# A change to a kernel

A Trainium2 kernel in raw Bass. Each change is traced through the code before it is run; then its result is given, and at the end why.

## The inputs

From the reference program:

~~~python
kernel_name = 'mk_audio_tower_d1_tok_aud1d256_r4_f6013a'
~~~

The reference program's inputs, by name, type and shape:

~~~text
x: float32 [16, 4000]
L0_attn_Wq: float32 [64, 512]
L0_attn_Wk: float32 [64, 512]
L0_attn_Wv: float32 [64, 512]
L0_attn_Wo: float32 [512, 64]
L0_ffn_sW1: float32 [64, 64]
L0_ffn_sb1: float32 [64]
L0_ffn_sW2: float32 [64, 128]
L0_ffn_sb2: float32 [128]
L0_ffn_sW3: float32 [128, 64]
L0_ffn_sb3: float32 [64]
L0_ffn_eW1: float32 [4, 64, 128]
L0_ffn_eb1: float32 [4, 128]
L0_ffn_eW2: float32 [4, 128, 64]
L0_ffn_eb2: float32 [4, 64]
L0_ffn_eW3: float32 [4, 64, 64]
L0_ffn_eb3: float32 [4, 64]
L0_ffn_gW: float32 [64, 4]
L0_ffn_gb: float32 [4]
~~~

## The kernel

This version passes the check below. Parts that the changes do not touch are left out, as marked.

~~~python
from contextlib import ExitStack
import numpy as np
import concourse.bass as bass
from concourse import mybir
ALU = mybir.AluOpType
ACT = mybir.ActivationFunctionType
F32 = mybir.dt.float32
F16 = mybir.dt.float16
I32 = mybir.dt.int32
AX_X = mybir.AxisListType.X
NB, NS = 16, 4000
UP, WIN = 4, 64
HOP = WIN // UP
NW = (UP * (NS - 1) + 1 - WIN) // WIN + 1
P = (NW + 1) // 2
TAP = 2 * HOP + 3
TAPS, TAPS0 = 36, 64
NBIN = WIN // 2 + 1
F, H, E = WIN, 8, 4
R = F // 2
NG = NB // 2
TB = 2 * P
TG = 2 * TB
QSCALE = 64.0
SCORE_SCALE = float(F) ** 0.5 / QSCALE
ALPHA, BETA = 0.12, 0.9
PARTS = ((0, 0, 2), (1, 0, 3), (0, 1, 4), (1, 1, 5), (2, None, 6), (3, None, 6))
EPS = 1e-5
STAGE = 512
OUT_BANK, LAST_BANK = 6, (7, 3)
def columns(sizes):
    at, out = 0, {}
    for name, n in sizes:
        out[name] = (at, at + n)
        at += n
    return out, at
CF, NCF = columns([("interp", 128), ("dft", 128), ("fold4", 128), ("minus_low", 1)])
CH, NCH = columns([("ident", 128), ("spread", 4 * 128)])
WA, NWA = columns([("q", H * F), ("k", H * F), ("v", H * F), ("o", H * F)])
WF, NWF = columns([("w1", E * 128 + F), ("gate", E), ("w2", E * F), ("w2s", 128), ("w3", 3 * F),
                   ("b1", E + 1), ("b2", 3), ("gb", E), ("b3", 2 * F)])
NV = 4 * E + 2
KV = 72
TAP_COLS = (slice(0, 4 * P), slice(4 * P, 8 * P), slice(8 * P, NB * P))
# ... lines 45 to 56 left out
        at = CF["dft"][0] + c * WIN
# ... lines 58 to 81 left out
def build(nc, x, cf_in, ch_in, wa_in, wf_in, out, y_dram):
    with ExitStack() as ctx:
        def sb(name, shape, dt=F32):
            return ctx.enter_context(nc.sbuf_tensor(name, shape, dt))
        def sem(name):
            return ctx.enter_context(nc.semaphore(name))
# ... lines 88 to 115 left out
        XT = sb("XT", [128, 3, TG], F16)
        YP = sb("YP", [128, 2, 2, 2, TG], F16)
        YS = sb("YS", [128, 3, H, TG], F16)
        probs = sb("probs", [P, 3, 4, TB])
        ZS = sb("ZS", [128, 2, 2, TG])
        h2 = sb("h2", [P, NB * 2, F])
        ln = sb("ln", [P, 4, F])
        lnsq = sb("lnsq", [P, 4, F])
        lnst = sb("lnst", [P, 6, 4])
        x2 = sb("x2", [P, 4, F])
        x2s = sb("x2s", [P, 2, 4, 2 * F], F16)
        X2T = sb("X2T", [128, NG, TG], F16)
        w1h = sb("w1h", [128, E * 128 + F + E], F16)
        w1l = sb("w1l", [128, E * 128 + F + E], F16)
        wg = sb("wg", [128, 2, E], F16)
        b3h = sb("b3h", [KV, 2 * F], F16)
        b3s = sb("b3s", [KV, 2 * F], F16)
        gt = sb("gt", [P, 5, NB, E])
        gs = sb("gs", [P, 8, NB])
        w16 = sb("w16", [P, NB, KV], F16)
        WT = sb("WT", [KV, NB, P], F16)
        H2r = sb("H2r", [128, 2, 2, TG])
        res = sb("res", [P, 2, 2, 2, F])
        ps = ctx.enter_context(nc.psum_tensor("ps", [128, 8, 512], F32))
        def half_bank(n, rows, tiles):
            return ps[0:rows, n, :].bitcast(F16)[:, 0:tiles * 128].rearrange("p (t n) -> p t n", t=tiles)
        ident16 = ch[:, slice(*CH["ident"])]
# ... lines 143 to 145 left out
        w16_set = sem("w16_set")
# ... lines 147 to 157 left out
        y_out = [[sem(f"y_out{i}_{k}") for k in range(2)] for i in range(2)]
        y_in = [[sem(f"y_in{i}_{k}") for k in range(2)] for i in range(3)]
        yd_mm, yd_hi, yd_lo = (sem(s) for s in ("yd_mm", "yd_hi", "yd_lo"))
        s_mm, s_act, z_mm, z_cp = (sem(s) for s in ("s_mm", "s_act", "z_mm", "z_cp"))
        ao_mm, h2_done = (sem(s) for s in ("ao_mm", "h2_done"))
        mirrored, packed = sem("mirrored"), sem("packed")
        ln_dve, ln_pool, x2s_done, x2t_mm, x2t_cp = (sem(s) for s in ("ln_dve", "ln_pool", "x2s_done", "x2t_mm", "x2t_cp"))
        w1_split, gate_mm, gate_dve, gate_act, b3_hi = (
            sem(s) for s in ("w1_split", "gate_mm", "gate_dve", "gate_act", "b3_hi"))
        route_done, wt_mm, wt_cp = (sem(s) for s in ("route_done", "wt_mm", "wt_cp"))
        l1_mm, l1_act, l1_dve, l2_mm, l2_act = (sem(s) for s in ("l1_mm", "l1_act", "l1_dve", "l2_mm", "l2_act"))
        wb_mm, mix_done, l3_mm, res_done = (
            sem(s) for s in ("wb_mm", "mix_done", "l3_mm", "res_done"))
# ... lines 171 to 174 left out
        def columns_of(b):
            return slice(0, TG) if b is None else slice(b * TB, (b + 1) * TB)
        unit_of = [(bb, half) for half in range(2) for bb in range(2)]
        def spread_bank(g, k):
            return 2 if (g, k) == (NG - 1, 1) else 5
        def shared_banks(g):
            return (0, 1) if g == NG - 1 else (3, 4)
        def y_bank(g, k):
            return 7 if g == 1 or (g, k) == (2, 1) else 6
        def stage_read(eng, g, k):
            eng.wait_ge(y_in[g % 3][k], sum(32 if n < 3 else 64 for n in range(g % 3, g + 1, 3) if n))
        @block.sync
        def _(sp):
            for i, cols in enumerate(TAP_COLS):
                if i == 1:
                    sp.wait_ge(pad_set, 2)
# ... lines 191 to 198 left out
            def send(g, k):
                if g < 3:
                    for hl, ready in enumerate((y_hi, y_lo)):
                        sp.wait_ge(ready, 2 * g + k - 1)
                        sp.dma_start(y_dram[g - 1][hl, k], YP[:, g % 2, hl, k, :]).then_inc(y_part_out[g - 1][k][hl], 16)
                    return
                sp.wait_ge(y_lo, 2 * g + k - 1)
                sp.dma_start(y_dram[g - 1][:, k, :, 0:TG].rearrange("h p n -> p h n"),
                             YP[:, g % 2, :, k, :]).then_inc(y_out[g % 2][k], 16)
# ... lines 208 to 247 left out
        def _(pe):
            mm = nc.tensor.matmul
            def keep_warm(count):
                for _ in range(count):
                    mm(ps[:, 0, :].rearrange("p (a n) -> p a n", a=4), warm[:],
                       warm[:].unsqueeze(1).broadcast_to([128, 4, 128]), start=True, stop=True)
# ... lines 254 to 301 left out
            def x_transpose(g):
# ... lines 303 to 307 left out
                if g >= 1:
                    pe.wait_ge(xt_cp, g)
                if g in (2, 3):
                    pe.wait_ge(y_lo, 2 * g - 2)
                if g >= 4:
                    pe.wait_ge(h2_done, g - 3)
                if g >= 5:
                    pe.wait_ge(x2t_cp, g - 4)
                xt = half_bank(7 if g else 1, 128, 4)
                for i in range(4):
                    for c in range(4):
                        f0 = R // 2 * (c % 2)
                        t = nc.tensor.transpose(xt[R * c:R * c + R, i, 0:P],
                                                xs[:, 4 * g + i, f0:f0 + R // 2, :].rearrange("p f r -> p (f r)"),
                                                ident16[0:P, 0:P])
                t.then_inc(xt_mm, 1)
            def y_project(g, k):
# ... lines 325 to 334 left out
                for i in range(4):
                    last = mm(ps[R * i:R * i + R, y_bank(g, k), 0:TG], scoreP[:, k, 8 * i:8 * i + 8, :].rearrange("p f m -> p (f m)"), XT[:, g % 3, :],
                              start=True, stop=True)
                last.then_inc(y_mm, 1)
            def y_part(i):
                p, b, bank = PARTS[i]
                cols = columns_of(b)
                if i == 0:
                    pe.wait_ge(xt_cp, 1)
                    pe.wait_ge(wprod_lo, 1)
                    pe.wait_ge(wout_cp, 1)
                if i == 5:
                    pe.wait_ge(yd_lo, 5)
                slot = 4 * (p % 2) + 2 * (p // 2)
                mm(ps[:, bank, cols], scoreW[:, slot:slot + 2].rearrange("p h f r -> p (h f r)"), XT[:, 0, cols],
                   start=True, stop=True).then_inc(yd_mm, 1)
            def scores(n):
# ... lines 352 to 357 left out
                if g == 0:
                    key = (2 * bb + cj) * P
                    for i in range(2):
                        pair = 2 * half + i
                        pe.wait_ge(yd_lo, (5 if half else 3 if bb else 1) + i)
                        for hl in range(2):
                            for j in range(2):
                                last = mm(ps[0:P, 2 * (n % 2) + j, i * TB:(i + 1) * TB],
                                          XT[F * j:F * j + F, 0, key:key + P],
                                          YS[F * j:F * j + F, 0, 2 * pair + hl, bb * TB:(bb + 1) * TB],
                                          start=(hl == 0), stop=(hl == 1))
                    last.then_inc(s_mm, 1)
                    return
                for j in range(2):
                    for c in range(4):
                        k0, k1 = R * c, min(R * c + R, P)
                        last = mm(ps[k0:k1, 2 * (n % 2) + j, 0:TG].rearrange("p (h n) -> p h n", h=2),
                                  XT[:, g % 3, (2 * bb + cj) * P + k0:(2 * bb + cj) * P + k1],
                                  YS[:, g % 3, 4 * half + 2 * j:4 * half + 2 * j + 2, bb * TB:(bb + 1) * TB],
                                  start=True, stop=True)
                last.then_inc(s_mm, 1)
            def mix(n):
                g, t = divmod(n, 8)
                u, cj = t // 2, t % 2
                bb, half = unit_of[u]
                keys = P - cj
                pe.wait_ge(s_act, n + 1)
                if cj == 0 and 4 * g + u >= 2:
                    pe.wait_ge(z_cp, 4 * g + u - 1)
                if n in (0, 2):
                    pe.wait_ge(yd_lo, 3 + n // 2)
                for hh in range(4):
                    last = mm(ps[R * hh:R * hh + R, 4 + bb, half * TB:(half + 1) * TB],
                              xn[0:keys, 4 * g + 2 * bb + cj, :], probs[0:keys, n % 3, hh, :],
                              start=(cj == 0), stop=(cj == 1))
                last.then_inc(z_mm, 1)
            def attn_out(g):
                pe.wait_ge(z_cp, 4 * g + 4)
                for t in range(4):
                    for half in range(2):
                        for c in range(4):
                            q0, q1 = R * c, min(R * c + R, P)
                            last = mm(ps[q0:q1, 7, t * F:(t + 1) * F], ZS[:, g % 2, half, t * P + q0:t * P + q1],
                                      outW[:, half, :], start=(half == 0), stop=(half == 1))
                last.then_inc(ao_mm, 1)
            def x2_transpose(g):
                pe.wait_ge(x2s_done, g + 1)
                pe.wait_ge(h2_done, min(g + 2, NG))
                if g == NG - 1:
                    pe.wait_ge(x2t_cp, g)
                xt = half_bank(7, 128, 4)
                for i in range(4):
                    for c in range(4):
                        last = nc.tensor.transpose(xt[R * c:R * c + R, i, 0:P], x2s[:, g % 2, i, R * c:R * c + R],
                                                   ident16[0:P, 0:P])
                last.then_inc(x2t_mm, 1)
            def gates(r):
                bank = 6 + r
                if r == 0:
                    pe.wait_ge(w1_split, 5)
                    pe.wait_ge(y_lo, 2 * NG - 2)
                pe.wait_ge(x2t_cp, 4 * r + 4)
                for i in range(NB):
                    row = NB * r + i
                    last = mm(ps[0:P, bank, 2 * i * E:2 * (i + 1) * E],
                              X2T[:, row // 4, (row % 4) * P:(row % 4 + 1) * P],
                              wg[:].rearrange("p k e -> p (k e)"), start=True, stop=True)
                last.then_inc(gate_mm, 1)
            def routing_T(r):
                pe.wait_ge(route_done, r + 1)
                pe.wait_ge(w16_set, 1)
                wt = half_bank(6 + r, KV, 8)
                for b in range(8):
                    last = nc.tensor.transpose(wt[:, b, 0:P], w16[:, 8 * r + b, :], ident16[0:P, 0:P])
                last.then_inc(wt_mm, 1)
            x_transpose(0)
            for i in range(4):
                y_part(i)
            x_transpose(1)
            for n in range(8 * NG):
# ... lines 438 to 455 left out
                if t == (5 if g == 1 else 4) and 1 <= g < NG - 2:
                    y_project(g + 2, 1)
                if t == (6 if g == 1 else 3) and g >= 1:
                    if g + 2 < NG:
                        pe.wait_ge(xt_cp, g + 3)
                    else:
                        pe.wait_ge(x2t_cp, g - 2)
                    attn_out(g - 1)
                if t == 7 and g >= 2:
                    x2_transpose(g - 2)
                if n == 8 * (NG - 2) + 1:
                    gates(0)
            for n in (8 * NG - 2, 8 * NG - 1):
                mix(n)
            def layer1(g, e):
                n = (E + 1) * g + e
                if n >= 3:
                    pg, pu = divmod(n - 3, E + 1)
                    if pu < 3:
                        pe.wait_ge(l1_act, 3 * pg + pu + 1)
                    else:
                        pe.wait_ge(l1_dve, 2 * pg + pu - 2)
                for k, w in enumerate((w1h, w1l)):
                    for c in range(2):
                        if e < E:
                            last = mm(ps[F * c:F * c + F, n % 3, 0:TG], w[:, e * 128 + F * c:e * 128 + F * c + F],
                                      X2T[:, g, :], start=(k == 0), stop=(k == 1))
                        else:
                            last = mm(ps[F * c:F * c + F, n % 3, 0:TB].rearrange("p (b n) -> p b n", b=2),
                                      w[:, E * 128:E * 128 + F],
                                      X2T[:, g, :].rearrange("p (b c n) -> p b c n", b=2, c=2)[:, :, c, :],
                                      start=(k == 0), stop=(k == 1))
                last.then_inc(l1_mm, 1)
            def layer2(g, k):
                if g >= 1 and k == 0:
                    pe.wait_ge(l2_act, 3 * g)
                if k < 2:
                    pe.wait_ge(l1_act, 3 * g + (2, 3)[k])
                    if k == 1:
                        pe.wait_ge(l1_dve, 2 * g + 1)
                    for j in range(2):
                        e = 2 * k + j
                        last = mm(ps[F * j:F * j + F, 3 + k, 0:TG],
                                  wf[:, WF["w2"][0] + e * F:WF["w2"][0] + (e + 1) * F], H1[:, g % 2, e, :],
                                  start=True, stop=True)
                else:
                    if g < NG - 1:
                        pe.wait_ge(l2_act, 3 * g + 2)
                    pe.wait_ge(l1_dve, 2 * g + 2)
                    for m in range(2):
                        for c in range(2):
                            at = WF["w2s"][0] + F * m
                            last = mm(ps[F * m:F * m + F, shared_banks(g)[c], 0:TB], wf[F * c:F * c + F, at:at + F],
                                      H1[F * c:F * c + F, g % 2, E, 0:TB], start=True, stop=True)
                last.then_inc(l2_mm, 1)
            def spread(g, k):
                m = 2 * g + k
# ... lines 513 to 518 left out
                for c in range(2):
                    for e in range(2):
                        at = CH["spread"][0] + (2 * k + c) * 128 + F * e
                        o = ps[F * e:F * e + F, spread_bank(g, k), 0:TG].rearrange("p (b c n) -> p b c n", b=2, c=2)[:, :, c, :]
                        last = mm(o, ch[0:KV, at:at + F], WT[:, 2 * g:2 * g + 2, :], start=True, stop=True)
                last.then_inc(wb_mm, 1)
            def layer3(g):
                pe.wait_ge(mix_done, 2 * g + 2)
# ... lines 527 to 529 left out
                for t in range(4):
# ... lines 531 to 541 left out
                    if t == 3 or (g == NG - 1 and t == 1):
                        last.then_inc(l3_mm, 1)
            pe.wait_ge(w1_split, 5)
            pe.wait_ge(s_act, 8 * NG)
            for e in range(3):
                layer1(0, e)
            pe.wait_ge(x2t_cp, NG - 2)
            attn_out(NG - 1)
            for e in range(3, E + 1):
                layer1(0, e)
            routing_T(0)
            for g in range(NG + 1):
                if g < NG:
# ... lines 555 to 587 left out
        def parts(rows):
            return xs[:, rows, :, 0], xs[:, rows, :, 1], xn[:, rows, :]
# ... lines 590 to 592 left out
            def __init__(self, eng, s):
                self.eng, self.s, self.n = eng, s, 0
            def done(self, ins):
                ins.then_inc(self.s, 1)
                self.n += 1
                return self.n
            def wait(self, n=None):
                self.eng.wait_ge(self.s, self.n if n is None else n)
        @block.vector
        def _(dve):
# ... lines 603 to 615 left out
            def wide(row, rows, n, of):
                return of[:, row, rows].unsqueeze(2).broadcast_to([P, rows.stop - rows.start, n])
            def peaks(rows):
                return mag[:, rows, NBIN:NBIN + 1].broadcast_to([P, rows.stop - rows.start, NBIN])
            def power(rows, q):
                dve.wait_ge(sq_done, q)
                dve1_at["power", rows.start] = st.done(
                    v.tensor_tensor(spec2[:, rows, 1:NBIN - 1], spec2[:, rows, 1:NBIN - 1],
                                    spec2[:, rows, NBIN:F], ALU.add))
            def over(rows):
                dve1_at["over", rows.start] = st.done(
                    v.scalar_tensor_tensor(masked[:, rows, :], peaks(rows), -ALPHA, mag[:, rows, 0:NBIN],
                                           ALU.mult, ALU.add))
            def distance(rows):
                st.wait(st.done(v.tensor_tensor(masked[:, rows, :], masked[:, rows, :], mag[:, rows, 0:NBIN], ALU.mult)))
                dve1_at["dist", rows.start] = st.done(
                    v.scalar_tensor_tensor(dist[:, rows, :], peaks(rows), -BETA, masked[:, rows, :],
                                           ALU.mult, ALU.add))
# ... lines 634 to 650 left out
            def soft_minimum(rows):
                st.wait()
                dve1_at["token", rows.start] = st.done(
                    v.tensor_tensor(tok[:, rows, 0:NBIN], masked[:, rows, :], dist[:, rows, :], ALU.subtract))
            def total(rows, of, plus=0.0):
                st.wait()
                if plus:
                    st.done(v.scalar_tensor_tensor(norm[:, 1, rows], of[:, rows, 0], -plus, of[:, rows, R],
                                                   ALU.add, ALU.add))
                else:
                    st.done(v.tensor_tensor(norm[:, 1, rows], of[:, rows, 0], of[:, rows, R], ALU.add))
                st.wait(st.done(v.tensor_reduce(norm[:, 0, rows], of[:, rows, 0:NBIN], AX_X, ALU.add)))
                st.done(v.scalar_tensor_tensor(norm[:, 2, rows], norm[:, 0, rows], 2.0, norm[:, 1, rows],
                                               ALU.mult, ALU.subtract))
            def centre(rows):
                st.wait()
                dve1_at["centred", rows.start] = st.done(
                    v.scalar_tensor_tensor(mag[:, rows, 0:NBIN], wide(2, rows, NBIN, norm), -1.0 / F,
                                           tok[:, rows, 0:NBIN], ALU.mult, ALU.add))
            def square(rows):
                st.wait()
                st.done(v.tensor_tensor(masked[:, rows, :], mag[:, rows, 0:NBIN], mag[:, rows, 0:NBIN], ALU.mult))
            def variance(rows):
                st.wait()
                dve1_at["variance", rows.start] = st.done(
                    v.tensor_scalar(norm[:, 3, rows], norm[:, 2, rows], 1.0 / F, EPS, ALU.mult, ALU.add))
# ... lines 677 to 696 left out
            def x_take(g):
                dve.wait_ge(xt_mm, g + 1)
                if g >= 3:
                    dve.wait_ge(s_mm, 8 * (g - 2))
                v.tensor_copy(XT[:, g % 3, :].rearrange("p (t n) -> p t n", t=4),
                              half_bank(7 if g else 1, 128, 4)[:, :, 0:P]).then_inc(xt_cp, 1)
            def y_cast(g, k):
                m = 2 * g + k - 2
                dve.wait_ge(y_mm, m + 1)
                if g in (3, 4):
                    dve.wait_ge(y_part_out[g - 3][k][0], 16)
                if g >= 5:
                    dve.wait_ge(y_out[g % 2][k], 16 * ((g - 3) // 2))
                v.tensor_copy(YP[:, g % 2, 0, k, :], ps[:, y_bank(g, k), 0:TG]).then_inc(y_hi, 1)
            def y_rest(g, k):
                m = 2 * g + k - 2
                dve.wait_ge(y_hi, m + 1)
                if g in (3, 4):
                    dve.wait_ge(y_part_out[g - 3][k][1], 16)
                v.tensor_tensor(YP[:, g % 2, 1, k, :], ps[:, y_bank(g, k), 0:TG], YP[:, g % 2, 0, k, :],
                                ALU.subtract).then_inc(y_lo, 1)
            def y_take(g, k):
                y_cast(g, k)
                y_rest(g, k)
            def z_take(g, u):
                bb, half = unit_of[u]
                dve.wait_ge(z_mm, 8 * g + 2 * u + 2)
                if g >= 2:
                    dve.wait_ge(ao_mm, g - 1)
                v.tensor_copy(ZS[:, g % 2, half, bb * TB:(bb + 1) * TB],
                              ps[:, 4 + bb, half * TB:(half + 1) * TB]).then_inc(z_cp, 1)
            def add_attention(g):
                rows = slice(4 * g, 4 * g + 4)
                dve.wait_ge(ao_mm, g + 1)
                dve.wait_ge(mirrored, 2)
                v.scalar_tensor_tensor(h2[:, rows, :], ps[0:P, 7, 0:4 * F].rearrange("p (t f) -> p t f", f=F), 0.0,
                                       tok[:, rows, :], ALU.max, ALU.add).then_inc(h2_done, 1)
            def centre2(g):
                rows = slice(4 * g, 4 * g + 4)
                dve.wait_ge(h2_done, g + 1)
                v.tensor_reduce(lnst[:, 0, :], h2[:, rows, :], AX_X, ALU.add).then_inc(ln_dve, 1)
                dve.wait_ge(ln_dve, 3 * g + 1)
                if g >= 1:
                    dve.wait_ge(x2s_done, g)
                v.scalar_tensor_tensor(ln[:], lnst[:, 0, :].unsqueeze(2).broadcast_to([P, 4, F]), -1.0 / F,
                                       h2[:, rows, :], ALU.mult, ALU.add).then_inc(ln_dve, 1)
            def squares2(g):
                dve.wait_ge(ln_pool, 5 * g + 1)
                v.tensor_reduce(lnst[:, 2, :], lnsq[:], AX_X, ALU.add).then_inc(ln_dve, 1)
            def x2_take(g):
                dve.wait_ge(x2t_mm, g + 1)
                v.tensor_copy(X2T[:, g, :].rearrange("p (t n) -> p t n", t=4),
                              half_bank(7, 128, 4)[:, :, 0:P]).then_inc(x2t_cp, 1)
            gst = Steps(dve, gate_dve)
            def step(ins):
                gst.wait(gst.done(ins))
            def per_token(row):
                return gs[:, row].unsqueeze(2).broadcast_to([P, NB, E])
            def gate_logits(r):
                if r:
                    dve.wait_ge(wt_mm, r)
                dve.wait_ge(gate_mm, r + 1)
                gb = wf[0:P, slice(*WF["gb"])].unsqueeze(1).broadcast_to([P, NB, E])
                step(v.tensor_reduce(gt[:, 0], ps[0:P, 6 + r, 0:2 * NB * E].rearrange("p (t k e) -> p t e k", k=2, e=E),
                                     AX_X, ALU.add))
                step(v.tensor_tensor(gt[:, 0], gt[:, 0], gb, ALU.add))
                step(v.tensor_reduce(gs[:, 0], gt[:, 0], AX_X, ALU.max))
                gst.done(v.tensor_tensor(gt[:, 0], gt[:, 0], per_token(0), ALU.subtract))
                gate_at["logits", r] = gst.n
            def gate_softmax(r):
                dve.wait_ge(gate_act, 4 * r + 2)
                step(v.reciprocal(gt[:, 2], gt[:, 2]))
                step(v.tensor_tensor(gt[:, 1], gt[:, 1], gt[:, 2], ALU.mult))
                gst.done(v.tensor_reduce(gs[:, 1], gt[:, 1], AX_X, ALU.add))
            def gate_scale(r):
                gst.wait()
                step(v.reciprocal(gs[:, 2], gs[:, 1]))
                gst.done(v.tensor_tensor(gt[:, 1], gt[:, 1], per_token(2), ALU.mult))
            def count_wins(d):
                gst.wait()
                gst.done(v.tensor_tensor(gt[:, 0, :, 0:E - d], gt[:, 0, :, 0:E - d], gt[:, 1 + d, :, 0:E - d], ALU.add))
                gst.wait()
                gst.done(v.tensor_tensor(gt[:, 0, :, d:E], gt[:, 0, :, d:E], gt[:, 1 + d, :, 0:E - d], ALU.subtract))
            def gate_wins_near(r):
                gst.wait()
                for e in range(E):
                    gst.done(v.memset(gt[:, 0, :, e], float(e)))
                for d in range(1, E):
                    gst.done(v.tensor_tensor(gt[:, 1 + d, :, 0:E - d], gt[:, 1, :, 0:E - d], gt[:, 1, :, d:E], ALU.is_ge))
                count_wins(1)
            def gate_wins_far(r):
                for d in range(2, E):
                    count_wins(d)
            def gate_gap(r):
                gst.wait()
                gst.done(v.tensor_scalar(gt[:, 2], gt[:, 0], float(E - 1), None, ALU.is_equal))
                step(v.tensor_scalar(gt[:, 3], gt[:, 0], float(E - 2), None, ALU.is_equal))
                step(v.tensor_tensor(gt[:, 4], gt[:, 2], gt[:, 3], ALU.subtract))
                step(v.tensor_tensor(gt[:, 4], gt[:, 4], gt[:, 1], ALU.mult))
                gst.done(v.tensor_reduce(gs[:, 4], gt[:, 4], AX_X, ALU.add))
                gate_at["gap", r] = gst.n
            def gate_rows(r):
                dve.wait_ge(gate_act, 4 * r + 4)
                gst.done(v.tensor_tensor(gt[:, 2], gt[:, 2], per_token(5), ALU.mult))
                step(v.tensor_tensor(gt[:, 3], gt[:, 3], per_token(6), ALU.mult))
                step(v.tensor_tensor(gt[:, 0], gt[:, 2], gt[:, 3], ALU.add))
                wv = w16[:, 8 * r:8 * r + 8, 0:2 * NV].rearrange("p b (c v) -> p b c v", c=2)
                weight = gt[:, 0].rearrange("p (b c) e -> p b c e", c=2)
                for k in (0, 2 * E):
                    gst.done(v.tensor_copy(wv[:, :, :, k:k + E], weight))
                step(v.memset(wv[:, :, :, 4 * E:NV], 1.0))
                gst.done(v.tensor_tensor(wv[:, :, :, E:2 * E], weight, wv[:, :, :, 0:E], ALU.subtract))
                v.tensor_tensor(wv[:, :, :, 3 * E:4 * E], weight, wv[:, :, :, 0:E], ALU.subtract).then_inc(route_done, 1)
            def routing_take(r):
                dve.wait_ge(wt_mm, r + 1)
                v.tensor_copy(WT[:, 8 * r:8 * r + 8, :], half_bank(6 + r, KV, 8)[:, :, 0:P]).then_inc(wt_cp, 1)
            def part_low(i):
                p, b, bank = PARTS[i]
                cols = columns_of(b)
                dve.wait_ge(yd_hi, i + 1)
                v.tensor_tensor(YS[:, 0, 2 * p + 1, cols], ps[:, bank, cols], YS[:, 0, 2 * p, cols],
                                ALU.subtract).then_inc(yd_lo, 1)
# ... lines 819 to 855 left out
            for g in range(2, NG):
# ... lines 857 to 875 left out
                if g == NG - 1:
                    gate_gap(0)
                if g == NG - 2:
                    gate_softmax(0)
                    gate_scale(0)
                z_take(g, 2)
                x2_take(g - 2)
                squares2(g - 1)
            z_take(NG - 1, 3)
            gate_rows(0)
            def relu1(g, e):
                n = (E + 1) * g + e
                dve.wait_ge(l1_mm, n + 1)
                if g >= 2:
                    dve.wait_ge(l2_mm, 3 * (g - 1))
                wide1 = TG if e < E else TB
                v.tensor_scalar(H1[:, g % 2, e, 0:wide1], ps[:, n % 3, 0:wide1],
                                wf[:, WF["b1"][0] + e:WF["b1"][0] + e + 1],
                                0.0, ALU.add, ALU.max).then_inc(l1_dve, 1)
            def weigh(g, k):
                dve.wait_ge(l2_act, 3 * g + k + 1)
                dve.wait_ge(wb_mm, 2 * g + k + 1)
                if g >= 2:
                    dve.wait_ge(l3_mm, g - 1)
                v.tensor_tensor(H2[:, g % 2, k, :], H2r[:, g % 2, k, :], ps[:, spread_bank(g, k), 0:TG], ALU.mult).then_inc(mix_done, 1)
            def finish_last(b):
                dve.wait_ge(l3_mm, NG + b)
                if b == 0:
                    dve.wait_ge(out_done[1], 32 * (NG // 2 - 1))
                rows = slice(2 * NB - 4 + 2 * b, 2 * NB - 2 + 2 * b)
                v.tensor_tensor(res[:, 1, b], ps[0:P, LAST_BANK[b], 2 * b * F:2 * (b + 1) * F].rearrange("p (t f) -> p t f", f=F),
                                h2[:, rows, :], ALU.add).then_inc(res_done, 1)
            def finish(g):
                dve.wait_ge(l3_mm, g + 1)
                if g >= 2:
                    dve.wait_ge(out_done[g % 2], 32 * (g // 2))
                v.tensor_tensor(res[:, g % 2].rearrange("p b c f -> p (b c) f"),
                                ps[0:P, OUT_BANK, 0:4 * F].rearrange("p (t f) -> p t f", f=F),
                                h2[:, 4 * g:4 * g + 4, :], ALU.add).then_inc(res_done, 1)
# ... lines 915 to 956 left out
        def _(act):
# ... lines 958 to 967 left out
            def spectrum_square(q):
                act.wait_ge(dft_mm, q + 1)
                fn(spec2[:, 8 * q:8 * q + 8, :], ps[0:P, q, :].rearrange("p (t f) -> p t f", f=F),
                   ACT.Square).then_inc(sq_done, 1)
            spectrum_square(0)
            spectrum_square(1)
            act.wait_ge(idle_set, 1)
            fn(idle[:, 1:2], idle[:, 0:1], ACT.Sqrt)
            spectrum_square(2)
            spectrum_square(3)
            act.wait_ge(dve1, dve1_at["peak"])
            fn(mag[:, first, :], spec2[:, first, 0:NBIN + 1], ACT.Sqrt).then_inc(act1, 1)
            act.wait_ge(dve1, dve1_at["power", rest.start])
            fn(mag[:, others, 0:NBIN], spec2[:, others, 0:NBIN], ACT.Sqrt).then_inc(act1, 1)
            def mask(rows):
                act.wait_ge(dve1, dve1_at["over", rows.start])
                fn(masked[:, rows, :], masked[:, rows, :], ACT.Sigmoid).then_inc(act1, 1)
            def distance_plus(rows):
                act.wait_ge(dve1, dve1_at["dist", rows.start])
                fn(dist[:, rows, :], dist[:, rows, :], ACT.Softplus).then_inc(act1, 1)
            mask(first)
            act.wait_ge(wfold_mm, 1)
            fn(wkT[:].rearrange("p a n -> p (a n)"), ps[:, 5, 0:H // 2 * R], ACT.Copy).then_inc(wk_cp, 1)
            mask(others)
            distance_plus(first)
            distance_plus(others)
            act.wait_ge(vfold_mm, 1)
            fn(wvT[:].rearrange("p h n -> p (h n)"), ps[0:F, 3, 0:H * R], ACT.Copy).then_inc(wv_cp, 1)
            act.wait_ge(wprod_mm, 1)
            fn(scoreW[:].rearrange("p (i s) f r -> p i (s f r)", i=2), ps[:, 6:8, 0:4 * F],
               ACT.Copy, scale=QSCALE).then_inc(wprod_hi, 1)
            fn(idle[:, 2:3], idle[:, 0:1], ACT.Sigmoid)
            act.wait_ge(wout_mm, 1)
            fn(outW[:].rearrange("p a f -> p (a f)"), ps[:, 2, 0:2 * F], ACT.Copy).then_inc(wout_cp, 1)
            def part_high(i):
                p, b, bank = PARTS[i]
                cols = columns_of(b)
                act.wait_ge(yd_mm, i + 1)
                fn(YS[:, 0, 2 * p, cols], ps[:, bank, cols], ACT.Copy).then_inc(yd_hi, 1)
            for i in range(4):
                part_high(i)
            def gate_sigmoids(r):
                act.wait_ge(gate_dve, gate_at["logits", r])
                fn(gt[:, 1], gt[:, 0], ACT.Sigmoid).then_inc(gate_act, 1)
                fn(gt[:, 2], gt[:, 0], ACT.Sigmoid, scale=-1.0).then_inc(gate_act, 1)
            def gap_sigmoids(r):
                act.wait_ge(gate_dve, gate_at["gap", r])
                fn(gs[:, 5], gs[:, 4], ACT.Sigmoid).then_inc(gate_act, 1)
                fn(gs[:, 6], gs[:, 4], ACT.Sigmoid, scale=-1.0).then_inc(gate_act, 1)
            for n in range(8 * NG):
                act.wait_ge(s_mm, n + 1)
                if n >= 3:
                    act.wait_ge(z_mm, n - 2)
                fn(probs[:, n % 3].rearrange("p (j h) n -> p j (h n)", j=2), ps[0:P, 2 * (n % 2):2 * (n % 2) + 2, 0:TG],
                   ACT.Sigmoid, scale=SCORE_SCALE).then_inc(s_act, 1)
                if n in (0, 2):
                    part_high(4 + n // 2)
                if n in (6, 7):
                    hl = n - 6
                    act.wait_ge((y_hi, y_lo)[hl], 3)
                    act.dma_start(y_dram[1][hl, 0], YP[:, 0, hl, 0, :]).then_inc(y_part_out[1][0][hl], 16)
                if n == 8 * (NG - 2) + 4:
                    gate_sigmoids(0)
                if n == 8 * (NG - 1) + 7:
                    gap_sigmoids(0)
            def relu1(g, e):
                n = (E + 1) * g + e
                act.wait_ge(l1_mm, n + 1)
                if g >= 2:
                    act.wait_ge(l2_mm, 3 * (g - 1))
                fn(H1[:, g % 2, e, :], ps[:, n % 3, 0:TG], ACT.Relu,
                   bias=wf[:, WF["b1"][0] + e:WF["b1"][0] + e + 1]).then_inc(l1_act, 1)
            def relu2(g, k):
                n = 3 * g + k
                act.wait_ge(l2_mm, n + 1)
                if g >= 2:
                    act.wait_ge(l3_mm, g - 1)
                if k < 2:
                    dst, src = H2r[:, g % 2, k, :], ps[:, 3 + k, 0:TG]
# ... lines 1047 to 1054 left out
            for g in range(NG):
                for k in range(3):
# ... lines 1057 to 1061 left out
                    if g == 3 and k == 1:
                        gap_sigmoids(1)
            act.wait_ge(res_done, NG + 1)
            act.dma_start(out[NB - 2:NB, NW - 1, :].rearrange("(a b) f -> a b f", a=1),
                          res[P - 1:P, 1, :, 0, :]).then_inc(out_done[1], 16)
        @block.gpsimd
        def _(pool):
            v = nc.gpsimd
            v.memset(warm[:], 0.0).then_inc(warm_set, 1)
            v.memset(tapsT[:, 8 * P:NB * P], 0.0).then_inc(pad_pool, 1)
            v.memset(half_neg[:], -0.5).then_inc(half_set, 1)
            v.memset(idle[:], 0.0).then_inc(idle_set, 1)
            v.memset(w16[:, :, 2 * NV:KV], 0.0).then_inc(w16_set, 1)
            pool.wait_ge(half_set, 1)
            def inverse_deviation(rows, of):
                pool.wait_ge(dve1, dve1_at["variance", of.start])
                v.tensor_tensor(norm[:, 4, rows], norm[:, 3, rows], half_neg[0:P, rows],
                                ALU.pow).then_inc(rstd_done, 1)
            def split_rows(g):
                rows = slice(4 * g, 4 * g + 4)
                pool.wait_ge(rstd_done, min(g + 2, 7))
                v.tensor_tensor(xn[:, rows, :], mag[:, rows, 0:R],
                                norm[:, 4, rows].unsqueeze(2).broadcast_to([P, 4, R]), ALU.mult).then_inc(xn_pool, 1)
                high, low, full = parts(rows)
                pool.wait_ge(xn_pool, 2 * g - 1)
                v.tensor_copy(high, full).then_inc(xn_pool, 1)
                pool.wait_ge(xn_pool, 2 * g)
                v.tensor_tensor(low, full, high, ALU.subtract).then_inc(xs_pool, 1)
            def norm2(g):
                pool.wait_ge(ln_dve, 3 * g + 2)
                v.tensor_tensor(lnsq[:], ln[:], ln[:], ALU.mult).then_inc(ln_pool, 1)
                pool.wait_ge(ln_dve, 3 * g + 3)
                v.tensor_scalar(lnst[:, 3, :], lnst[:, 2, :], 1.0 / F, EPS, ALU.mult, ALU.add).then_inc(ln_pool, 1)
                pool.wait_ge(ln_pool, 5 * g + 2)
                v.tensor_tensor(lnst[:, 4, :], lnst[:, 3, :], half_neg[0:P, 0:4], ALU.pow).then_inc(ln_pool, 1)
                pool.wait_ge(ln_pool, 5 * g + 3)
                v.tensor_tensor(x2[:], ln[:], lnst[:, 4, :].unsqueeze(2).broadcast_to([P, 4, F]),
                                ALU.mult).then_inc(ln_pool, 1)
                pool.wait_ge(ln_pool, 5 * g + 4)
                if g >= 2:
                    pool.wait_ge(x2t_mm, g - 1)
                v.tensor_copy(x2s[:, g % 2, :, 0:F], x2[:]).then_inc(ln_pool, 1)
                pool.wait_ge(ln_pool, 5 * g + 5)
                v.tensor_tensor(x2s[:, g % 2, :, F:2 * F], x2[:], x2s[:, g % 2, :, 0:F],
                                ALU.subtract).then_inc(x2s_done, 1)
            pool.wait_ge(dve1, dve1_at["squares", first.start])
            for g in range(2):
                rows = slice(4 * g, 4 * g + 4)
                v.tensor_tensor(norm[:, 4, rows], norm[:, 2, rows], half_neg[0:P, rows], ALU.pow).then_inc(rstd_done, 1)
            pool.wait_ge(rstd_done, 2)
            v.tensor_scalar(norm[:, 4, 4:8], norm[:, 4, 4:8], float(F) ** 0.5, None, ALU.mult).then_inc(rstd_done, 1)
            split_rows(1)
            pool.wait_ge(wprod_lo, 1)
            for k in range(2):
                v.tensor_copy(scoreP[:, k].rearrange("p f (j i) -> p i j f", i=2),
                              scoreW[:, :, :, 0].rearrange("p (i a j) f -> p i a j f", i=2, a=2)[:, :, k]).then_inc(packed, 1)
            pool.wait_ge(act1, 6)
            v.tensor_tensor(tok[:, later, 0:NBIN], masked[:, later, :], dist[:, later, :],
                            ALU.subtract).then_inc(token_pool, 1)
            def square_rows(rows):
                v.tensor_tensor(masked[:, rows, :], mag[:, rows, 0:NBIN], mag[:, rows, 0:NBIN],
                                ALU.mult).then_inc(square_pool, 1)
            pool.wait_ge(dve1, dve1_at["total", third.start])
            v.tensor_scalar(norm[:, 5, third], norm[:, 2, third], 1.0 / F, None, ALU.mult).then_inc(centre_pool, 1)
            pool.wait_ge(centre_pool, 1)
            v.tensor_tensor(mag[:, third, 0:NBIN], tok[:, third, 0:NBIN],
                            norm[:, 5, third].unsqueeze(2).broadcast_to([P, third.stop - third.start, NBIN]),
                            ALU.subtract).then_inc(centre_pool, 1)
            pool.wait_ge(centre_pool, 2)
            square_rows(third)
            inverse_deviation(slice(8, 12), third)
            split_rows(2)
            inverse_deviation(slice(12, 16), third)
            split_rows(3)
            pool.wait_ge(dve1, dve1_at["centred", later.start])
            square_rows(later)
            pool.wait_ge(token_pool, 1)
            for rows in (slice(0, 16), later):
                v.tensor_copy(tok[:, rows, NBIN:F], tok[:, rows, NBIN - 2:0:-1]).then_inc(mirrored, 1)
            inverse_deviation(slice(16, 20), later)
            split_rows(4)
            pool.wait_ge(ffn_w_in, 16)
            v.tensor_copy(w1h[:], wf[:, 0:E * 128 + F + E]).then_inc(w1_split, 1)
            pool.wait_ge(w1_split, 1)
            v.tensor_tensor(w1l[:], wf[:, 0:E * 128 + F + E], w1h[:], ALU.subtract).then_inc(w1_split, 1)
            b3 = wf[0:KV, slice(*WF["b3"])]
            v.tensor_copy(b3h[:], b3).then_inc(b3_hi, 1)
            pool.wait_ge(b3_hi, 1)
            v.tensor_scalar(b3h[:], b3h[:], cf[0:KV, slice(*CF["minus_low"])], None, ALU.mult).then_inc(b3_hi, 1)
            pool.wait_ge(b3_hi, 2)
# ... lines 1152 to 1162 left out
def stacked(*blocks):
    return np.concatenate([a for a, n in blocks for _ in range(n)], axis=0)
def kernel(**inputs):
# ... lines 1166 to 1174 left out
    def put(name, at, rows, block):
        c0 = WF[name][0] + at
        wf[rows:rows + block.shape[0], c0:c0 + block.shape[1]] = block
# ... lines 1178 to 1205 left out
    aps = [nc.dram_tensor(n, v.shape, mybir.dt.from_np(v.dtype), kind="ExternalInput").ap() for n, v in arrays.items()]
    out = nc.dram_tensor("tower_out", (NB, NW, F), F32, kind="ExternalOutput").ap()
    y_stage = [nc.dram_tensor(f"y_stage{g}", (2, 2, 128, TG if g < 3 else STAGE), F16, kind="Internal").ap()
# ... lines 1209 to 1213 left out
~~~

## The check

Each version is built for the chip and then run in the instruction-level simulator with its race detector on. The run must end, and the outputs must be finite and agree with the reference within bounds. A version can fail by a data race, a semaphore race, a deadlock, NaN or inf, wrong values, a read of memory that it has not written, or a refusal by the build. The simulator fills memory that was never written with NaN and refuses most reads of bytes that still belong to an earlier tile.

## Change 1, to the kernel above

~~~diff
--- before.py
+++ after.py
@@ -26,6 +26,7 @@
 ALPHA, BETA = 0.12, 0.9
 PARTS = ((0, 0, 2), (1, 0, 3), (0, 1, 4), (1, 1, 5), (2, None, 6), (3, None, 6))
 EPS = 1e-5
+NX = NG - 2
 STAGE = 512
 OUT_BANK, LAST_BANK = 6, (7, 3)
 def columns(sizes):
@@ -123,8 +124,8 @@
         lnsq = sb("lnsq", [P, 4, F])
         lnst = sb("lnst", [P, 6, 4])
         x2 = sb("x2", [P, 4, F])
-        x2s = sb("x2s", [P, 2, 4, 2 * F], F16)
-        X2T = sb("X2T", [128, NG, TG], F16)
+        x2s = sb("x2s", [128, 2, 4, 2 * F], F16)
+        X2T = sb("X2T", [128, NG, 4, 128], F16)
         w1h = sb("w1h", [128, E * 128 + F + E], F16)
         w1l = sb("w1l", [128, E * 128 + F + E], F16)
         wg = sb("wg", [128, 2, E], F16)
@@ -161,7 +162,9 @@
         s_mm, s_act, z_mm, z_cp = (sem(s) for s in ("s_mm", "s_act", "z_mm", "z_cp"))
         ao_mm, h2_done = (sem(s) for s in ("ao_mm", "h2_done"))
         mirrored, packed = sem("mirrored"), sem("packed")
-        ln_dve, ln_pool, x2s_done, x2t_mm, x2t_cp = (sem(s) for s in ("ln_dve", "ln_pool", "x2s_done", "x2t_mm", "x2t_cp"))
+        ln_dve, ln_pool, x2s_done, x2t_mm, x2t_cp, x2s_pad = (
+            sem(s) for s in ("ln_dve", "ln_pool", "x2s_done", "x2t_mm", "x2t_cp", "x2s_pad"))
+        x2t_in = [sem("x2t_in0"), sem("x2t_in1")]
         w1_split, gate_mm, gate_dve, gate_act, b3_hi = (
             sem(s) for s in ("w1_split", "gate_mm", "gate_dve", "gate_act", "b3_hi"))
         route_done, wt_mm, wt_cp = (sem(s) for s in ("route_done", "wt_mm", "wt_cp"))
@@ -181,6 +184,13 @@
             return (0, 1) if g == NG - 1 else (3, 4)
         def y_bank(g, k):
             return 7 if g == 1 or (g, k) == (2, 1) else 6
+        def x2_ready(eng, g):
+            if g < NX:
+                eng.wait_ge(x2t_in[g % 2], 16 * (g // 2 + 1))
+            else:
+                eng.wait_ge(x2t_cp, g - NX + 1)
+        def x2_cols(g):
+            return X2T[:, g, :, 0:P]
         def stage_read(eng, g, k):
             eng.wait_ge(y_in[g % 3][k], sum(32 if n < 3 else 64 for n in range(g % 3, g + 1, 3) if n))
         @block.sync
@@ -311,8 +321,6 @@
                     pe.wait_ge(y_lo, 2 * g - 2)
                 if g >= 4:
                     pe.wait_ge(h2_done, g - 3)
-                if g >= 5:
-                    pe.wait_ge(x2t_cp, g - 4)
                 xt = half_bank(7 if g else 1, 128, 4)
                 for i in range(4):
                     for c in range(4):
@@ -404,11 +412,11 @@
                 pe.wait_ge(x2s_done, g + 1)
                 pe.wait_ge(h2_done, min(g + 2, NG))
                 if g == NG - 1:
-                    pe.wait_ge(x2t_cp, g)
+                    pe.wait_ge(x2t_cp, 1)
                 xt = half_bank(7, 128, 4)
                 for i in range(4):
                     for c in range(4):
-                        last = nc.tensor.transpose(xt[R * c:R * c + R, i, 0:P], x2s[:, g % 2, i, R * c:R * c + R],
+                        last = nc.tensor.transpose(xt[R * c:R * c + R, i, 0:P], x2s[0:P, g % 2, i, R * c:R * c + R],
                                                    ident16[0:P, 0:P])
                 last.then_inc(x2t_mm, 1)
             def gates(r):
@@ -416,11 +424,13 @@
                 if r == 0:
                     pe.wait_ge(w1_split, 5)
                     pe.wait_ge(y_lo, 2 * NG - 2)
-                pe.wait_ge(x2t_cp, 4 * r + 4)
+                x2_ready(pe, NX - 1 if r else 3)
+                if r:
+                    x2_ready(pe, NG - 1)
                 for i in range(NB):
                     row = NB * r + i
                     last = mm(ps[0:P, bank, 2 * i * E:2 * (i + 1) * E],
-                              X2T[:, row // 4, (row % 4) * P:(row % 4 + 1) * P],
+                              X2T[:, row // 4, row % 4, 0:P],
                               wg[:].rearrange("p k e -> p (k e)"), start=True, stop=True)
                 last.then_inc(gate_mm, 1)
             def routing_T(r):
@@ -459,16 +469,16 @@
                     if g + 2 < NG:
                         pe.wait_ge(xt_cp, g + 3)
                     else:
-                        pe.wait_ge(x2t_cp, g - 2)
+                        pe.wait_ge(h2_done, g - 1)
                     attn_out(g - 1)
-                if t == 7 and g >= 2:
-                    x2_transpose(g - 2)
-                if n == 8 * (NG - 2) + 1:
+                if n == 8 * (NG - 2) + 3:
                     gates(0)
             for n in (8 * NG - 2, 8 * NG - 1):
                 mix(n)
             def layer1(g, e):
                 n = (E + 1) * g + e
+                if e == 0:
+                    x2_ready(pe, g)
                 if n >= 3:
                     pg, pu = divmod(n - 3, E + 1)
                     if pu < 3:
@@ -478,12 +488,12 @@
                 for k, w in enumerate((w1h, w1l)):
                     for c in range(2):
                         if e < E:
-                            last = mm(ps[F * c:F * c + F, n % 3, 0:TG], w[:, e * 128 + F * c:e * 128 + F * c + F],
-                                      X2T[:, g, :], start=(k == 0), stop=(k == 1))
+                            last = mm(ps[F * c:F * c + F, n % 3, 0:TG].rearrange("p (t n) -> p t n", t=4), w[:, e * 128 + F * c:e * 128 + F * c + F],
+                                      x2_cols(g), start=(k == 0), stop=(k == 1))
                         else:
                             last = mm(ps[F * c:F * c + F, n % 3, 0:TB].rearrange("p (b n) -> p b n", b=2),
                                       w[:, E * 128:E * 128 + F],
-                                      X2T[:, g, :].rearrange("p (b c n) -> p b c n", b=2, c=2)[:, :, c, :],
+                                      X2T[:, g].rearrange("p (b c) n -> p b c n", c=2)[:, :, c, 0:P],
                                       start=(k == 0), stop=(k == 1))
                 last.then_inc(l1_mm, 1)
             def layer2(g, k):
@@ -545,7 +555,7 @@
             pe.wait_ge(s_act, 8 * NG)
             for e in range(3):
                 layer1(0, e)
-            pe.wait_ge(x2t_cp, NG - 2)
+            pe.wait_ge(h2_done, NG - 1)
             attn_out(NG - 1)
             for e in range(3, E + 1):
                 layer1(0, e)
@@ -744,9 +754,8 @@
                 dve.wait_ge(ln_pool, 5 * g + 1)
                 v.tensor_reduce(lnst[:, 2, :], lnsq[:], AX_X, ALU.add).then_inc(ln_dve, 1)
             def x2_take(g):
-                dve.wait_ge(x2t_mm, g + 1)
-                v.tensor_copy(X2T[:, g, :].rearrange("p (t n) -> p t n", t=4),
-                              half_bank(7, 128, 4)[:, :, 0:P]).then_inc(x2t_cp, 1)
+                dve.wait_ge(x2t_mm, g - NX + 1)
+                v.tensor_copy(x2_cols(g), half_bank(7, 128, 4)[:, :, 0:P]).then_inc(x2t_cp, 1)
             gst = Steps(dve, gate_dve)
             def step(ins):
                 gst.wait(gst.done(ins))
@@ -879,7 +888,6 @@
                     gate_softmax(0)
                     gate_scale(0)
                 z_take(g, 2)
-                x2_take(g - 2)
                 squares2(g - 1)
             z_take(NG - 1, 3)
             gate_rows(0)
@@ -1014,6 +1022,11 @@
                 act.wait_ge(gate_dve, gate_at["gap", r])
                 fn(gs[:, 5], gs[:, 4], ACT.Sigmoid).then_inc(gate_act, 1)
                 fn(gs[:, 6], gs[:, 4], ACT.Sigmoid, scale=-1.0).then_inc(gate_act, 1)
+            def x2_turn(g):
+                if g == 0:
+                    act.wait_ge(x2s_pad, 1)
+                act.wait_ge(x2s_done, g + 1)
+                act.dma_start_transpose(X2T[:, g], x2s[:, g % 2].rearrange("p t c -> p (t c)")).then_inc(x2t_in[g % 2], 16)
             for n in range(8 * NG):
                 act.wait_ge(s_mm, n + 1)
                 if n >= 3:
@@ -1026,7 +1039,9 @@
                     hl = n - 6
                     act.wait_ge((y_hi, y_lo)[hl], 3)
                     act.dma_start(y_dram[1][hl, 0], YP[:, 0, hl, 0, :]).then_inc(y_part_out[1][0][hl], 16)
-                if n == 8 * (NG - 2) + 4:
+                if n % 8 == 7 and 2 <= n // 8:
+                    x2_turn(n // 8 - 2)
+                if n == 8 * (NG - 2) + 6:
                     gate_sigmoids(0)
                 if n == 8 * (NG - 1) + 7:
                     gap_sigmoids(0)
@@ -1072,6 +1087,7 @@
             v.memset(half_neg[:], -0.5).then_inc(half_set, 1)
             v.memset(idle[:], 0.0).then_inc(idle_set, 1)
             v.memset(w16[:, :, 2 * NV:KV], 0.0).then_inc(w16_set, 1)
+            v.memset(x2s[:], 0.0).then_inc(x2s_pad, 1)
             pool.wait_ge(half_set, 1)
             def inverse_deviation(rows, of):
                 pool.wait_ge(dve1, dve1_at["variance", of.start])
@@ -1098,11 +1114,13 @@
                 v.tensor_tensor(x2[:], ln[:], lnst[:, 4, :].unsqueeze(2).broadcast_to([P, 4, F]),
                                 ALU.mult).then_inc(ln_pool, 1)
                 pool.wait_ge(ln_pool, 5 * g + 4)
+                if g == 0:
+                    pool.wait_ge(x2s_pad, 1)
                 if g >= 2:
-                    pool.wait_ge(x2t_mm, g - 1)
-                v.tensor_copy(x2s[:, g % 2, :, 0:F], x2[:]).then_inc(ln_pool, 1)
+                    x2_ready(pool, g - 2)
+                v.tensor_copy(x2s[0:P, g % 2, :, 0:F], x2[:]).then_inc(ln_pool, 1)
                 pool.wait_ge(ln_pool, 5 * g + 5)
-                v.tensor_tensor(x2s[:, g % 2, :, F:2 * F], x2[:], x2s[:, g % 2, :, 0:F],
+                v.tensor_tensor(x2s[0:P, g % 2, :, F:2 * F], x2[:], x2s[0:P, g % 2, :, 0:F],
                                 ALU.subtract).then_inc(x2s_done, 1)
             pool.wait_ge(dve1, dve1_at["squares", first.start])
             for g in range(2):
~~~

### Trace

1. Hunks in order.
- Constant `NX = NG - 2`. With NS=4000: NW=249, P=125, TB=250, TG=500, NG=8, so NX=6.
- `x2s` grows to 128 partitions; `X2T` becomes [128, 8, 4, 128] F16.
- New semaphores `x2s_pad`, `x2t_in[0]`, `x2t_in[1]`.
- Helpers `x2_ready` and `x2_cols`.
- `x_transpose` loses a `x2t_cp` wait (bank 7).
- `x2_transpose` waits `x2t_cp` 1 and reads 0:P.
- `gates` waits through `x2_ready`, and its X2T index changes.
- The main loop: `attn_out` waits `h2_done`, `x2_transpose(g-2)` goes, and `gates(0)` moves from n=49 to n=51.
- `layer1` waits `x2_ready` and has new access patterns; the wait before `attn_out(NG-1)` changes.
- `x2_take` is rebased by NX, and its call in the DVE loop goes.
- The ACT queue gets `x2_turn` (DMA transpose) at the end of groups 2..7; `gate_sigmoids(0)` moves to n=54.
- Pool gets a memset of `x2s`, a wait on it, and `x2_ready(pool, g-2)`.

2. Space. X2T grows by 8·12·2 = 192 bytes per partition, and `x2s` keeps its bytes per partition. Growth is small; no sum is needed.

3. Is the DMA transpose legal? Source `x2s[:, g % 2]` is [128, 512] of 2-byte elements and the destination is [128, 4, 128] in SBUF, issued from ACT. The Trainium skill (DMA page) asks for HWDGE, a 2-byte dtype, a partition count that is a multiple of 16 and an SBUF destination; 128 meets it. The layout needed is X2T[c, t, n] = x2s[n, 128t+c], a block transpose of four 128-column blocks. The skill does not give the method's exact block order; the shape fits the natural one. All printed transposes run on one ACT stream, so the two-stream corruption does not arise.

4. Are rows 125..127 written before they are read? `v.memset(x2s[:], 0.0)` covers both slots, and `x2_turn(0)` waits `x2s_pad` 1. Pool itself waits `x2s_pad` before the g=0 copy, so cross-core order holds too. X2T columns 125..127 receive zeros and no printed consumer reads past 0:P. Closed.

5. Bank 7 after the removed waits. x_transpose(7) waits `h2_done` 4, so attn_out(3) has been read. attn_out(4) at g=5 waits `xt_cp` 8. attn_out(5) waits `h2_done` 5, attn_out(6) waits 6, attn_out(7) waits 7; each is the read of its predecessor. No x2 transpose for groups 0..5 touches bank 7 any more. x2_transpose(6) waits `h2_done` 8, x2_transpose(7) waits `x2t_cp` 1, and gates(1) waits `x2t_cp` 2. The bank is ordered throughout.

6. Counts of the PE path. x2_transpose(6) makes `x2t_mm` 1 and x2_take(6) waits 6-6+1=1; x2_take(7) waits 2. The calls for 6 and 7 are in left-out lines. `x2_ready(7)` waits `x2t_cp` 2. Consistent.

7. Semaphore race on `x2t_in`? Even: turns 0, 2, 4 give 16, 32, 48. x2_turn(2) waits `x2s_done` 3, which follows norm2(2), which waited `x2t_in[0]` 16. x2_turn(4) waits norm2(4), which waited 32. Odd: turn 3 follows norm2(3), which waited 16; turn 5 follows norm2(5), which waited 32. Each semaphore has one DMA in flight, so no wait can be met by a mixture. The same waits order the reuse of the x2s slots; norm2(6) and norm2(7) wait 48 on their parity.

8. Deadlock? ACT at n=47 waits `x2s_done` 4: norm2(3) needs squares2(3), issued by DVE at the end of g=4. At n=63 it needs norm2(5), whose squares2(5) ends DVE's g=6 after z_take(6, 2), that is `z_mm` 54 from mix(53), which does not need n=63. `gate_sigmoids(0)` at n=54 needs `s_mm` 55. gate_softmax(0) stands before z_take(6, 2), whose `z_cp` 27 is first needed by mix(56). scores(54) does not need that. No printed cycle; parts of the DVE loop are left out.

9. gates(0) reads `X2T[:, row // 4, ...]` for rows 0..15, groups 0, 1, 2 and 3. Its wait is `x2_ready(pe, NX - 1 if r else 3)`, for r=0 `x2t_in[1]` >= 32. That covers turns 1 and 3 directly. Group 0: turn 3 waits `x2s_done` 4, and Pool reached norm2(3) only after norm2(2), which waited `x2t_in[0]` 16. Covered.
Group 2 needs `x2t_in[0]` >= 32. Does turn 3's completion imply it? Turn 3 needs norm2(3), which waits only `x2_ready(pool, 1)`. Turn 2 was issued at n=39 and turn 3 at n=47 on the same ACT queue, but the skill's DMA page says completion is not FIFO per issuing engine, and two DMAs through one engine are not ordered.

10. Does another path bring that order to PE by n=51? The only earlier waiter on `x2t_in[0]` 32 is Pool in norm2(4), just before its copy to `x2s`. What follows that wait: `ln_pool` 25 and `x2s_done` 5. Waiters on these: centre2(5) (`x2s_done` 5), squares2(5) (`ln_pool` 26) and ACT's x2_turn(4) at n=55.
centre2(5) needs `h2_done` 6, which follows attn_out(5), which PE issues in iteration 51 just before gates(0). PE's own waits there are `h2_done` 5 and `z_cp` 24; z_take(5, 3) and add_attention(4) do not depend on centre2(5). squares2(4) waits only `ln_pool` 21, norm2(4)'s first increment, ahead of the turn-2 wait. `s_act` up to about 52 comes from ACT before n=55. `y_lo` 14 is unrelated. `w1_split` 5 is raised in left-out Pool lines; printed order puts the weight split after split_rows(4), and nothing printed places norm2(4) before it. So turn 2's write of `X2T[:, 2]` and gates(0)'s read of it have no printed ordering through a wait for turn 2's own count.

11. Contrast with gates(1): groups 4..7. `x2_ready(5)` covers 5; group 4 is waited by norm2(6), then `x2s_done` 7, x2_transpose(6), `x2t_cp` 1, and the wait for 2. Covered. layer1 waits each group's own semaphore at e=0, so its reads close.

12. Weighing. Shapes, bank 7, slots, counts and progress hold. The values would normally come out right, since turn 2 is issued eight score steps before turn 3. The one open place is the RAW pair in step 9: a DMA write of X2T group 2 against the PE read in gates(0), ordered only if same-queue completion order is assumed, which the skill denies. The forecast is a data race reported at gates(0); the remaining doubt is whether left-out Pool lines supply an edge, or the detector takes a queue as ordered.

Verdict before the run: it fails with a data race (chance of passing: 36 in 100).

### Result

The version passed the check.

## Why change 1 passed

A near version failed with a data race:

~~~text
RaceCondition: Serialization hazard (Pool instruction with Q7 core 6 writing SBUF partitions 96-111 then Pool instruction with Q7 core 0 writing SBUF partitions 96-111): the earlier instruction is Pool instruction #9 and engine Pool is only synchronized with Pool instructions through #4 when the current instruction issues; two Q7 cores both reading, or both writing, the same 16 SBUF partitions at the same time can corrupt data and hang the Pool engine (seen on trn2 hardware). Make the Pool engine wait for the earlier instruction's completion before it issues the current one.
Earlier instruction:
[cut]
~~~

From that version to this one:

~~~diff
--- before.py
+++ after.py
@@ -163,6 +163,7 @@
         ao_mm, h2_done = (sem(s) for s in ("ao_mm", "h2_done"))
         mirrored, packed = sem("mirrored"), sem("packed")
-        ln_dve, ln_pool, x2s_done, x2t_mm, x2t_cp, x2t_in, x2s_pad = (
-            sem(s) for s in ("ln_dve", "ln_pool", "x2s_done", "x2t_mm", "x2t_cp", "x2t_in", "x2s_pad"))
+        ln_dve, ln_pool, x2s_done, x2t_mm, x2t_cp, x2s_pad = (
+            sem(s) for s in ("ln_dve", "ln_pool", "x2s_done", "x2t_mm", "x2t_cp", "x2s_pad"))
+        x2t_in = [sem("x2t_in0"), sem("x2t_in1")]
         w1_split, gate_mm, gate_dve, gate_act, b3_hi = (
             sem(s) for s in ("w1_split", "gate_mm", "gate_dve", "gate_act", "b3_hi"))
@@ -186,5 +187,5 @@
         def x2_ready(eng, g):
             if g < NX:
-                eng.wait_ge(x2t_in, 16 * (g + 1))
+                eng.wait_ge(x2t_in[g % 2], 16 * (g // 2 + 1))
             else:
                 eng.wait_ge(x2t_cp, g - NX + 1)
@@ -1026,5 +1027,5 @@
                     act.wait_ge(x2s_pad, 1)
                 act.wait_ge(x2s_done, g + 1)
-                act.dma_start_transpose(X2T[:, g], x2s[:, g % 2].rearrange("p t c -> p (t c)")).then_inc(x2t_in, 16)
+                act.dma_start_transpose(X2T[:, g], x2s[:, g % 2].rearrange("p t c -> p (t c)")).then_inc(x2t_in[g % 2], 16)
             for n in range(8 * NG):
                 act.wait_ge(s_mm, n + 1)
@@ -1087,5 +1088,5 @@
             v.memset(idle[:], 0.0).then_inc(idle_set, 1)
             v.memset(w16[:, :, 2 * NV:KV], 0.0).then_inc(w16_set, 1)
-            v.memset(x2s[96:128], 0.0).then_inc(x2s_pad, 1)
+            v.memset(x2s[:], 0.0).then_inc(x2s_pad, 1)
             pool.wait_ge(half_set, 1)
             def inverse_deviation(rows, of):
@@ -1114,4 +1115,6 @@
                                 ALU.mult).then_inc(ln_pool, 1)
                 pool.wait_ge(ln_pool, 5 * g + 4)
+                if g == 0:
+                    pool.wait_ge(x2s_pad, 1)
                 if g >= 2:
                     x2_ready(pool, g - 2)
~~~

The place shown to break is the padding memset. It is now `v.memset(x2s[:], 0.0)`; the near version had `v.memset(x2s[96:128], 0.0)`. Q7 cores are counted from the operand's start partition, so that operand gave partitions 96-111 to core 0. A Pool memset starting at partition 0 and reaching row 111 gives them to core 6. The message reports core 6, then core 0, both writing 96-111, with Pool synchronized only through instruction #4 when the earlier one is #9. It does not name the pair. The later one is the x2s memset, the only printed Pool operand that starts at 96. The earlier one is likely `v.memset(w16[:, :, 2 * NV:KV], 0.0)`, which starts at 0 and is printed just before; five memsets are printed ahead of the x2s one, which fits #5 to #9. The addresses need not overlap. Starting at 0 keeps each core on its own partitions. The split of `x2t_in` and the new wait before the g=0 copy act later than this pair and cannot order it. The rule comes from the message; the GPSIMD page agrees that successive Pool instructions do not synchronize the cores.

The pair the trace blamed, turn 2's write of group 2 and the read in `gates(0)`, was not reported. No printed wait orders it directly. Left-out lines raise part of `w1_split`, which `gates(0)` waits on; otherwise the detector may order DMAs of one queue. The run does not tell which. The DMA page denies that order as a general rule, but it also says that an engine's semaphore increment lands only after that engine's earlier writes, which could order two transfers that use the same engines. The pass does not settle this pair on a chip.

The trace in hindsight. Step 12 turned the open pair of steps 9 and 10 into a forecast of a reported race. Step 10's "no printed ordering" is not "no ordering": `gates(0)` also has `pe.wait_ge(w1_split, 5)`, and only two of those five increments are printed. Step 12 also left open how the checker treats one queue, then ranked the race first anyway. Its "which the skill denies" was too strong: the page's example is a later DMA on fewer engines, while turns 2 and 3 have the same shape. The wait itself, `x2_ready(pe, NX - 1 if r else 3)`, was read correctly: 32 on `x2t_in[1]`.

Step 4 checked that rows 125 to 127 are written, that `x2_turn(0)` and the g=0 copy wait on `x2s_pad`, and that no printed consumer reads the padding columns. It never set the new memset beside the preceding Pool instructions core by core. The six printed memsets, `x2s[:]` among them, all start at partition 0, which would have closed the Pool risk. The recounts in steps 6, 7, 8 and 11 stand; step 3's block order was left open, and the passing values support the natural one.

To carry over. When a Pool memset is added, compare its start partition with those of the Pool instructions issued just before it, since operands in different tensors can still put two Q7 cores on the same 16 partitions. An ordering missing from the printed lines is weak ground for forecasting a reported race when one awaited semaphore is partly raised in left-out lines.
